# A change to a kernel

A Trainium2 kernel in raw Bass for eight cores. Each change is traced through the code before it is run; then its result is given, and at the end why.

## The inputs

From the reference program:

~~~python
kernel_name = 'mk_macaron_d1_jaxref_1024_5a7643'
def setup_inputs(seed: int = 0):
    np.random.seed(seed)
    _w = jnp.asarray
    def _L0_attn_setup():
        import jax, jax.numpy as jnp
        import numpy as np
        D_MODEL = 1024
        N_HEAD = 16
        HEAD_DIM = D_MODEL // N_HEAD
        LN_EPS = 1e-05
        def _split_heads(y, B, T):
            return y.reshape(B, T, N_HEAD, HEAD_DIM).transpose(1, 0, 2, 3)
        def _layernorm(y, gamma, beta):
            mu = jnp.mean(y, axis=-1, keepdims=True)
            var = jnp.mean(jnp.square(y - mu), axis=-1, keepdims=True)
            return (y - mu) * jax.lax.rsqrt(var + LN_EPS) * gamma + beta
        key = jax.random.key(seed)
        ks = jax.random.split(key, 8)
        B, T = (2, 2048)
        s = 1.0 / np.sqrt(D_MODEL)
        x = jax.random.normal(ks[0], (B, T, D_MODEL), dtype=jnp.float32)
        Wq = jax.random.uniform(ks[1], (D_MODEL, D_MODEL), jnp.float32, -s, s)
        Wk = jax.random.uniform(ks[2], (D_MODEL, D_MODEL), jnp.float32, -s, s)
        Wv = jax.random.uniform(ks[3], (D_MODEL, D_MODEL), jnp.float32, -s, s)
        Wg = jax.random.uniform(ks[4], (D_MODEL, D_MODEL), jnp.float32, -s, s)
        Wo = jax.random.uniform(ks[5], (D_MODEL, D_MODEL), jnp.float32, -s, s)
        gamma = jnp.ones((D_MODEL,), jnp.float32)
        beta = jnp.zeros((D_MODEL,), jnp.float32)
        return {'x': x, 'Wq': Wq, 'Wk': Wk, 'Wv': Wv, 'Wg': Wg, 'Wo': Wo, 'gamma': gamma, 'beta': beta}
    _L0_attn_in = _L0_attn_setup()
    def _L0_ffn_setup():
        import jax, jax.numpy as jnp
        import numpy as np
        DIM = 1024
        def _reference_tuple_inner(x, W_r, W_k, W_v, mu_r, mu_k):
            B, T, C = x.shape
            x_prev = jnp.concatenate([jnp.zeros((B, 1, C), x.dtype), x[:, :-1, :]], axis=1)
            xr = mu_r * x + (1.0 - mu_r) * x_prev
            xk = mu_k * x + (1.0 - mu_k) * x_prev
            r = jax.nn.sigmoid(jnp.einsum('btc,dc->btd', xr, W_r))
            k = jnp.einsum('btc,dc->btd', xk, W_k)
            k_act = jnp.square(jax.nn.relu(k))
            out = r * jnp.einsum('btc,dc->btd', k_act, W_v)
            new_state = x[:, -1, :]
            return (out, new_state)
        key = jax.random.key(seed)
        ks = jax.random.split(key, 6)
        B, T, C = (8, 2048, DIM)
        x = jax.random.normal(ks[0], (B, T, C), dtype=jnp.float32)
        s = 1.0 / np.sqrt(C)
        W_r = jax.random.uniform(ks[1], (C, C), jnp.float32, -s, s)
        W_k = jax.random.uniform(ks[2], (C, C), jnp.float32, -s, s)
        W_v = jax.random.uniform(ks[3], (C, C), jnp.float32, -s, s)
        mu_r = jax.random.uniform(ks[4], (C,), jnp.float32)
        mu_k = jax.random.uniform(ks[5], (C,), jnp.float32)
        return {'x': x, 'W_r': W_r, 'W_k': W_k, 'W_v': W_v, 'mu_r': mu_r, 'mu_k': mu_k}
    _L0_ffn_in = _L0_ffn_setup()
    _d = {
        "L0_attn_x": _L0_attn_in["x"],
        "L0_attn_Wq": _L0_attn_in["Wq"],
        "L0_attn_Wk": _L0_attn_in["Wk"],
        "L0_attn_Wv": _L0_attn_in["Wv"],
        "L0_attn_Wg": _L0_attn_in["Wg"],
        "L0_attn_Wo": _L0_attn_in["Wo"],
        "L0_attn_gamma": _L0_attn_in["gamma"],
        "L0_attn_beta": _L0_attn_in["beta"],
        "L0_ffn_W_r": _L0_ffn_in["W_r"],
        "L0_ffn_W_k": _L0_ffn_in["W_k"],
        "L0_ffn_W_v": _L0_ffn_in["W_v"],
        "L0_ffn_mu_r": _L0_ffn_in["mu_r"],
        "L0_ffn_mu_k": _L0_ffn_in["mu_k"],
    }
    _x0 = _d["L0_attn_x"]
    _d["L0_attn_x"] = jax.random.normal(jax.random.fold_in(jax.random.key(seed), 1), (32, 2048, 1024), dtype=_x0.dtype)
    del _x0
    return _d
~~~

## The kernel

This version passes the check below. Parts that the changes do not touch are left out, as marked.

~~~python
import numpy as np
import concourse.bass as bass
import concourse.mybir as mybir
from concourse.bass_utils import run_bass_kernel_spmd
F32 = mybir.dt.float32
BF16 = mybir.dt.bfloat16
AF = mybir.ActivationFunctionType
ALU = mybir.AluOpType
NCORES = 8
B_PER_CORE = 4
T = 2048
D = 1024
NJ = 8
NG = 16
TW = 512
CT = 128
UP = 130
W_NAMES = ["wr", "wkf", "wvf", "wq", "wk", "wv", "wg", "wo"]
NSTEP = 3 * NG
A0, F2 = NG, 2 * NG
NN = NG * NJ
def is_attn(i):
    return A0 <= i < F2
def lx(i):
    if i <= 17:
        return i
    return 2 * i - 17 if i <= 33 else i + 16
def ly(a):
    return 18 + 2 * a
def ffn_units():
    n, out = 0, {}
    for i in range(NSTEP):
        if not is_attn(i):
            for kind in ("K", "R", "O", "V") if i == F2 else ("K", "R", "V"):
                for m in range(NJ):
                    out[i, kind, m] = n
                    n += 1
    return out
def extras(N):
    a, j = N // NJ, N % NJ
    if j < 4:
        return [("V", NJ * a + 2 * j), ("V", NJ * a + 2 * j + 1)]
    if a >= 1:
        return [("O", NJ * (a - 1) + 2 * (j - 4)), ("O", NJ * (a - 1) + 2 * (j - 4) + 1)]
    return []
def attn_units():
    out = {("G", 0): 0}
    n = 1
    for N in range(NN):
        for key in [("Q", N), ("K", N)] + ([("G", N + 1)] if N + 1 < NN else []) + extras(N):
            out[key] = n
            n += 1
    return out
FU = ffn_units()
AU = attn_units()
FU1 = FU[A0 - 1, "V", NJ - 1] + 1
AU_LAST = [max(n for n in AU.values() if n % 3 == b) // 3 + 1 for b in range(3)]
def tile(j):
    return slice(TW * j, TW * j + TW)
def bt(ap):
    return ap.rearrange("p (b t) -> p b t", b=4)
def build_program():
    nc = bass.Bass("TRN2", target_bir_lowering=False)
    d_x = nc.dram_tensor("x", [NG, NJ, 128, TW], F32, kind="ExternalInput").ap()
    d_w = {n: nc.dram_tensor(n, [D, D], F32, kind="ExternalInput").ap() for n in W_NAMES}
    d_vecs = nc.dram_tensor("vecs", [128, 64], F32, kind="ExternalInput").ap()
    d_maskf = nc.dram_tensor("maskf", [128, 256], F32, kind="ExternalInput").ap()
    d_o = nc.dram_tensor("o", [NG, NJ, 128, TW], F32, kind="ExternalOutput").ap()
    d_x1 = nc.dram_tensor("x1", [NG, NJ, 128, TW], F32, kind="Internal").ap()
    d_x2 = nc.dram_tensor("x2", [NG, NJ, 128, TW], F32, kind="Internal").ap()
    d_ws = {n: nc.dram_tensor(n + "_s", [128, NJ * D], BF16, kind="Internal").ap()
            for n in ["wr", "wkf", "wvf", "wo"]}
    def at(name, width, dtype, offset, parts=128):
        return nc.alloc_sbuf_tensor_at("s_" + name, [parts, width], dtype, offset=offset)
    KB = 1024
    BASE = 16512
    FW = BASE
    AW = FW + 48 * KB
    SH = AW + 80 * KB
    W = [{}, {}]
    for n, name in enumerate(["wkf", "wr", "wvf"]):
        W[0][name] = at("W_" + name, NJ * D, BF16, FW + 16 * KB * n)
    for n, name in enumerate(["wv", "wg", "wq", "wk", "wo"]):
        W[0][name] = at("W_" + name, NJ * D, BF16, AW + 16 * KB * n)
    for n, name in enumerate(["wkf", "wr", "wvf"]):
        W[1][name] = at("W2_" + name, NJ * D, BF16, AW + 16 * KB * n)
    wo_raw = at("wo_raw", NJ * D, BF16, AW + 32 * KB)
    xres = at("xres", NJ * TW, F32, AW + 64 * KB)
    V = at("V", 4 * D, BF16, FW)
# ... lines 90 to 118 left out
    U = at("U", 4 * NJ * UP, BF16, o)
# ... lines 120 to 131 left out
    vecs = at("vecs", 64, F32, o + 512)
# ... lines 133 to 141 left out
    xk, kact, sg = [xk1, xk2], [kact1, kact2], [s1, s2]
    xn, yraw = [xn0, xn1], [yraw0, yraw1]
    Uv = U[:].rearrange("p (r t) -> p r t", t=UP)
    P = [nc.alloc_psum_tensor(f"P{b}", [128, 512], F32) for b in range(8)]
    PS0, PS1, PY, PH, PL = P[3], P[4], P[5], P[6], P[7]
    PSS = [PS0, PS1]
# ... lines 148 to 154 left out
    s_w = [{n: sem(f"w{p}_landed_{n}") for n in names}
           for p, names in enumerate([["wkf", "wr", "wvf", "wq", "wk", "wv", "wg", "wo"], ["wkf", "wr", "wvf"]])]
    s_wst = {n: sem("w_stored_" + n) for n in ["wkf", "wr", "wvf", "wo"]}
    s_wo_raw = sem("wo_raw_landed")
    s_wo_sc = sem("wo_scaled")
# ... lines 160 to 173 left out
    v_cen, v_app = sem("x_centred"), sem("x_normed")
    v_yc, v_yn = sem("y_centred"), sem("y_normed")
    t_k, t_r, t_v = sem("mm_ffn_k"), sem("mm_ffn_r"), sem("mm_ffn_v")
    v_carry, v_d, v_xk, v_xr = sem("carry_ready"), sem("d_ready"), sem("xk_ready"), sem("xr_ready")
    v_kact, v_x = sem("kact_ready"), sem("x_updated")
    t_q, t_kk, t_g, t_vt, t_o = sem("mm_q"), sem("mm_k"), sem("mm_g"), sem("mm_vt"), sem("mm_o")
# ... lines 180 to 186 left out
    s_kt = [sem(f"kT_landed_{s}") for s in range(3)]
    mur1 = lambda j: vecs[:, 32 + j:33 + j]
    muk1 = lambda j: vecs[:, 40 + j:41 + j]
    def phase(i):
        return 0 if i < A0 else 1
    def fidx(i):
        return i if i < A0 else i - NG
    def xsrc(i):
        return (d_x, d_x1, d_x2)[i // NG][i % NG]
    with nc.Block() as block:
        @block.sync
        def sync(e):
            e.dma_start(out=vecs[:, 0:32], in_=d_vecs[:, 0:32]).then_inc(s_vecs, 16)
            def load(i, h):
                e.dma_start(out=xres[:, 2048 * h:2048 * h + 2048].rearrange("p (j w) -> p j w", j=4),
                            in_=xsrc(i)[4 * h:4 * h + 4].rearrange("j p w -> p j w")).then_inc(s_xr[h], 16)
            def ffn(i):
                F = fidx(i)
                dst = (d_x1 if i < A0 else d_o)[i % NG]
                for h in range(2):
                    e.wait_ge(v_x, 4 * F + 2 * h + 2)
                    e.dma_start(out=dst[4 * h:4 * h + 4].rearrange("j p w -> p j w"),
                                in_=xres[:, 2048 * h:2048 * h + 2048].rearrange("p (j w) -> p j w", j=4)
                                ).then_inc(s_xo[h], 16)
                if i + 1 < NSTEP and not is_attn(i + 1):
                    for h in range(2):
                        e.wait_ge(s_xo[h], 16 * (F + 1))
                        load(i + 1, h)
            for h in range(2):
                load(0, h)
            for n in ["wkf", "wr", "wvf"]:
                e.wait_ge(s_w[0][n], 16)
                e.dma_start(out=d_ws[n], in_=W[0][n][:]).then_inc(s_wst[n], 16)
            for i in range(A0):
                ffn(i)
                if i == 4:
                    e.wait_ge(s_wo_sc, 8)
                    e.dma_start(out=d_ws["wo"], in_=wo_raw[:]).then_inc(s_wst["wo"], 16)
            for h in range(2):
                e.wait_ge(s_xo[h], 16 * NG)
            e.wait_ge(s_wst["wo"], 16)
            e.dma_start(out=W[0]["wo"][:], in_=d_ws["wo"]).then_inc(s_w[0]["wo"], 16)
            for N in range(NN):
                n = AU["K", N]
                e.wait_ge(evA[n % 3], n // 3 + 1)
                if N >= 3:
                    e.wait_ge(t_y, N - 2)
                e.dma_start(out=bt(kT[N % 3][:]), in_=k_[N % 3][:], transpose=True).then_inc(s_kt[N % 3], 16)
                if N == NN - 4:
                    e.wait_ge(t_vt, NN)
                    e.wait_ge(s_wst["wkf"], 16)
                    e.dma_start(out=W[1]["wkf"][:], in_=d_ws["wkf"]).then_inc(s_w[1]["wkf"], 16)
            e.wait_ge(t_g, NN)
            e.wait_ge(s_wst["wr"], 16)
            e.dma_start(out=W[1]["wr"][:], in_=d_ws["wr"]).then_inc(s_w[1]["wr"], 16)
            e.wait_ge(t_q, NN)
            e.wait_ge(s_wst["wvf"], 16)
            e.dma_start(out=W[1]["wvf"][:], in_=d_ws["wvf"]).then_inc(s_w[1]["wvf"], 16)
            e.wait_ge(t_o, NN)
            for s in range(4):
# ... lines 247 to 257 left out
        def gpsimd(e):
            def wload(name, dst, s):
                e.dma_start(out=dst.rearrange("p (i e) -> p i e", i=NJ),
                            in_=d_w[name].rearrange("(i p) e -> p i e", p=128)).then_inc(s, 16)
            def xbload(i):
                for h in range(2):
                    if i > 0:
                        e.wait_ge(v_app, 4 * (i - 1) + 2 * h + 2)
                    if i >= F2:
                        for s in range(4):
                            e.wait_ge(s_xao[s], 16 * 2 * (i - F2 + 1))
                    elif i >= A0:
                        e.wait_ge(s_xo[h], 16 * (i - A0 + 1))
                    e.dma_start(out=xb[:, 2048 * h:2048 * h + 2048].rearrange("p (j w) -> p j w", j=4),
                                in_=xsrc(i)[4 * h:4 * h + 4].rearrange("j p w -> p j w")).then_inc(s_xb[h], 16)
            def xaload(z):
                if z >= 4:
                    e.wait_ge(s_xao[z % 4], 16 * (z // 4))
                e.dma_start(out=xa[z % 4][:], in_=d_x1[z // NJ, z % NJ]).then_inc(s_xa[z % 4], 16)
            def xastore(z):
                if z // NJ == NG - 1:
                    n = FU[F2, "O", z % NJ]
                    e.wait_ge(evF[n % 6], n // 6 + 1)
                else:
                    n = AU["O", z]
                    e.wait_ge(evA[n % 3], n // 3 + 1)
                e.dma_start(out=d_x2[z // NJ, z % NJ], in_=xa[z % 4][:]).then_inc(s_xao[z % 4], 16)
            xbload(0)
            wload("wkf", W[0]["wkf"], s_w[0]["wkf"])
            e.dma_start(out=mask[:], in_=d_maskf[:, 0:128]).then_inc(s_mask, 16)
            e.dma_start(out=ident[:], in_=d_maskf[:, 128:256]).then_inc(s_ident, 16)
            wload("wr", W[0]["wr"], s_w[0]["wr"])
            wload("wvf", W[0]["wvf"], s_w[0]["wvf"])
            xbload(1)
            for i in range(A0):
                xbload(i + 2)
                if i == 0:
                    wload("wo", wo_raw, s_wo_raw)
                elif i <= 3:
                    name = ("wk", "wv", "wg")[i - 1]
                    wload(name, W[0][name], s_w[0][name])
                elif i == 6:
                    e.wait_ge(s_wst["wo"], 16)
                    wload("wq", W[0]["wq"], s_w[0]["wq"])
            e.wait_ge(t_v, NJ * NG)
            for n in ["wkf", "wr", "wvf"]:
                e.wait_ge(s_wst[n], 16)
            for z in range(4):
                xaload(z)
            for a in range(NG):
                if a >= 1:
                    for m in range(NJ):
                        z = NJ * (a - 1) + m
                        xastore(z)
                        if m >= 1:
                            xaload(z + 3)
                        if m == 5:
                            xbload(A0 + a + 2)
                    xaload(NJ * a + 3)
                else:
                    xbload(A0 + a + 2)
            for m in range(NJ):
                z = NJ * (NG - 1) + m
# ... lines 321 to 323 left out
            for i in range(F2, NSTEP - 2):
                xbload(i + 2)
        @block.tensor
        def tensor(e):
            def mm(*args, **kw):
                return e.matmul(*args, skip_group_check=True, **kw)
            def col(wt, k, m):
                return wt[:, D * k + 128 * m:D * k + 128 * m + 128]
            def stats(L, src, squares, s_src, src0, s_squares, squares0):
                if L > 0:
                    e.wait_ge(a_rs, L)
                for j in range(NJ):
                    e.wait_ge(s_squares, squares0 + j + 1)
                    if s_src is not None:
                        e.wait_ge(s_src[j // 4], src0)
                    mm(PL[0:1, :], onesneg[:], src[:, tile(j)], start=(j == 0), stop=(j == NJ - 1))
                    i = mm(PL[64:65, :], onespos[:], squares[:, tile(j)], start=(j == 0), stop=(j == NJ - 1),
                           tile_position=(0, 64))
                i.then_inc(t_stat, 1)
            def xstats(i):
                stats(lx(i), xb, xsq, s_xb, 16 * (i + 1), a_xsq, NJ * i)
            def ystats(a):
                stats(ly(a), yraw[a % 2], ysq, None, 0, v_ysq, NJ * a)
            def bcast_mean(L):
                e.wait_ge(a_ems, L + 1)
                e.wait_ge(v_var, L + 1)
                mm(PL[:, :], ones1b[:], ems[:, :], start=True, stop=True).then_inc(t_fb1, 1)
            def bcast_rstd(L):
                e.wait_ge(a_ep_row, L + 1)
                e.wait_ge(a_nm, L + 1)
                mm(PL[:, :], ones1b[:], eps_[:, :], start=True, stop=True).then_inc(t_fb2, 1)
            def fbank(i, kind, m):
                n = FU[i, kind, m]
                if n >= 6:
                    e.wait_ge(evF[n % 6], n // 6)
                if FU1 <= n < FU1 + 6:
                    if n % 6 < 3:
                        e.wait_ge(evA[n % 6], AU_LAST[n % 6])
                    elif n % 6 < 5:
                        e.wait_ge(v_st, 2 * NN)
                    else:
                        e.wait_ge(a_y, NN)
                return P[n % 6]
            def ffn_k(i, m):
                F, wt = fidx(i), W[phase(i)]["wkf"]
                if m == 0 and F % NG == 0:
                    e.wait_ge(s_w[phase(i)]["wkf"], 16)
                p = fbank(i, "K", m)
                for k in range(NJ):
                    if m == 0:
                        e.wait_ge(v_xk, NJ * F + k + 1)
                    n = mm(p[:, :], col(wt, k, m), xk[phase(i)][:, tile(k)], start=(k == 0), stop=(k == NJ - 1))
                n.then_inc(t_k, 1)
            def ffn_r(i, m):
                F, wt = fidx(i), W[phase(i)]["wr"]
                if m == 0 and F % NG == 0:
                    e.wait_ge(s_w[phase(i)]["wr"], 16)
                p = fbank(i, "R", m)
                for k in range(NJ):
                    if m == 0:
                        e.wait_ge(v_xr, NJ * F + k + 1)
                    n = mm(p[:, :], col(wt, k, m), xr[:, tile(k)], start=(k == 0), stop=(k == NJ - 1))
                n.then_inc(t_r, 1)
            def ffn_v(i, m):
                F, wt = fidx(i), W[phase(i)]["wvf"]
                if m == 0 and F % NG == 0:
                    e.wait_ge(s_w[phase(i)]["wvf"], 16)
                p = fbank(i, "V", m)
                for k in range(NJ):
                    if m == 0:
                        e.wait_ge(v_kact, NJ * F + k + 1)
                    n = mm(p[:, :], col(wt, k, m), kact[phase(i)][:, tile(k)], start=(k == 0), stop=(k == NJ - 1))
                n.then_inc(t_v, 1)
            def ffn(i):
                nxt = i + 1 < NSTEP
                for m in range(NJ):
                    ffn_k(i, m)
                    if nxt and m == 0:
                        xstats(i + 1)
                    elif nxt and m == 2:
                        bcast_mean(lx(i + 1))
                    elif nxt and m == 4:
                        bcast_rstd(lx(i + 1))
                for m in range(NJ):
                    ffn_r(i, m)
                if i == 2:
                    e.wait_ge(s_wo_raw, 16)
                    e.wait_ge(s_betab, 1)
                    e.wait_ge(a_rs, lx(i + 1) + 1)
                    for m in range(NJ):
                        for k in range(NJ):
                            n = mm(PL[:, 4 * m:4 * m + 1], col(wo_raw, k, m), betab[:, k:k + 1],
                                   start=(k == 0), stop=(k == NJ - 1))
                    n.then_inc(s_wob_mm, 1)
                for m in range(NJ):
                    ffn_v(i, m)
            def abank(kind, idx):
                n = AU[kind, idx]
                if n >= 3:
                    e.wait_ge(evA[n % 3], n // 3)
                else:
                    e.wait_ge(evF[n], FU1 // 6)
                return P[n % 3]
            def proj(kind, N, w, signal):
                a, j = N // NJ, N % NJ
                if j == 0:
                    e.wait_ge(v_app, 4 * (A0 + a) + 4)
                if N == 0:
                    e.wait_ge(s_w[0][w], 16)
                p = abank(kind, N)
                for k in range(NJ):
                    n = mm(p[:, :], col(W[0][w], k, j), xn[a % 2][:, tile(k)], start=(k == 0), stop=(k == NJ - 1))
                n.then_inc(signal, 1)
            def v_tile(z):
                a, n, b = z // NJ, (z % NJ) // 4, z % 4
                if z == 0:
                    e.wait_ge(s_w[0]["wv"], 16)
                p = abank("V", z)
                for k in range(NJ):
                    i = mm(p[:, :], xn[a % 2][:, TW * k + 128 * b:TW * k + 128 * b + 128],
                           W[0]["wv"][:, D * k + 512 * n:D * k + 512 * n + 512], start=(k == 0), stop=(k == NJ - 1))
                i.then_inc(t_vt, 1)
            def o_tile(z):
                a, m = z // NJ, z % NJ
                if z == 0:
                    e.wait_ge(s_w[0]["wo"], 16)
                if m == 0:
                    e.wait_ge(v_yn, 4 * a + 4)
                p = abank("O", z) if a < NG - 1 else fbank(F2, "O", m)
                for k in range(NJ):
                    n = mm(p[:, :], col(W[0]["wo"], k, m), yraw[a % 2][:, tile(k)], start=(k == 0), stop=(k == NJ - 1))
                n.then_inc(t_o, 1)
# ... lines 456 to 473 left out
            def outputs(N):
# ... lines 475 to 483 left out
                for b in range(4):
                    for hh in range(2):
                        v0 = D * b + 128 * j + 64 * hh
                        i = mm(PY[64 * hh:64 * hh + 64, 128 * b:128 * b + 128], V[:, v0:v0 + 64],
                               st[N % 2][hh][:, 128 * b:128 * b + 128], start=(b == 0), stop=False,
                               tile_position=(0, 64 * hh))
                i.then_inc(t_yi, 1)
                e.wait_ge(v_hp, N + 1)
                e.wait_ge(s_kt[N % 3], 16 * (N // 3 + 1))
                if a < NG - 1:
                    if N > 0:
                        e.wait_ge(v_h, N)
                    mm(PH[:, :], ident[:], hp[N % 3][:], start=True, stop=False)
                    for b in range(4):
                        i = mm(PH[:, 128 * b:128 * b + 128], kT[N % 3][:, 128 * b:128 * b + 128],
                               V[:, D * b + 128 * j:D * b + 128 * j + 128], start=False, stop=(b == 3))
                    i.then_inc(t_h, 1)
                e.wait_ge(t_yi, N + 1)
                for b in range(4):
                    i = mm(PY[:, 128 * b:128 * b + 128], hp[N % 3][:, 128 * b:128 * b + 128],
                           q[N % 3][:, 128 * b:128 * b + 128], start=False, stop=(b == 3))
                i.then_inc(t_y, 1)
            e.wait_ge(s_memset, 7)
            xstats(0)
            bcast_mean(0)
            bcast_rstd(0)
            for i in range(A0):
                ffn(i)
            for n in ["wkf", "wr", "wvf"]:
                e.wait_ge(s_wst[n], 16)
            proj("G", 0, "wg", t_g)
            e.wait_ge(s_ident, 16)
            for N in range(NN):
                a, j = N // NJ, N % NJ
                L = ly(a - 1) if j == 2 else lx(A0 + a + 1)
                ln = (j == 2 and a >= 1) or j == 4
                if ln and j == 2:
                    ystats(a - 1)
                elif ln:
                    xstats(A0 + a + 1)
                proj("Q", N, "wq", t_q)
                if N >= 1:
                    scores(N - 1)
                proj("K", N, "wk", t_kk)
                if ln:
                    bcast_mean(L)
                if N >= 2:
                    outputs(N - 2)
                if N + 1 < NN:
                    proj("G", N + 1, "wg", t_g)
                if ln:
                    bcast_rstd(L)
                for kind, z in extras(N):
                    if kind == "V":
# ... lines 538 to 541 left out
            scores(NN - 1)
            ffn_k(i, 0)
            outputs(NN - 2)
            ffn_k(i, 1)
            outputs(NN - 1)
            ffn_k(i, 2)
            ffn_k(i, 3)
            ystats(NG - 1)
            ffn_k(i, 4)
# ... lines 551 to 569 left out
        def scalar(e):
            def squares(i, j):
                if j % 4 == 0:
                    e.wait_ge(s_xb[j // 4], 16 * (i + 1))
                if j == 0 and i > 0:
                    e.wait_ge(t_stat, lx(i - 1) + 1)
                e.activation(xsq[:, tile(j)], xb[:, tile(j)], AF.Square).then_inc(a_xsq, 1)
            def ln_mean(L):
                e.wait_ge(t_stat, L + 1)
                e.copy(ems[:, :], PL[0:1, :]).then_inc(a_ems, 1)
                e.activation(msq[:, :], PL[0:1, :], AF.Square).then_inc(a_sq, 1)
            def ln_rstd(L):
                e.wait_ge(v_var, L + 1)
                e.activation(msq[:, :], msq[:, :], AF.Ln, bias=epsb[:]).then_inc(a_ln, 1)
                e.wait_ge(a_ln, L + 1)
                e.activation(eps_[:, :], msq[:, :], AF.Exp, scale=-0.5).then_inc(a_ep_row, 1)
            def ln_nm(L, s_before, before):
                if before:
                    e.wait_ge(s_before, before)
                e.wait_ge(t_fb1, L + 1)
                e.copy(nm[:], PL[:, :]).then_inc(a_nm, 1)
            def ln_rs(L):
                e.wait_ge(t_fb2, L + 1)
                e.copy(rs[:], PL[:, :]).then_inc(a_rs, 1)
            def relu(i, m):
                F, n = fidx(i), FU[i, "K", m]
                e.wait_ge(t_k, NJ * F + m + 1)
                if NJ * F + m >= 2:
                    e.wait_ge(v_kact, NJ * F + m - 1)
                e.activation(kr[m % 2][:], P[n % 6][:, :], AF.Relu).then_inc(evF[n % 6], 1)
            def sigmoid(i, m):
                F, n = fidx(i), FU[i, "R", m]
                e.wait_ge(t_r, NJ * F + m + 1)
                if m == 0 and F > 0:
                    e.wait_ge(v_x, 4 * F)
                e.activation(sg[phase(i)][:, tile(m)], P[n % 6][:, :], AF.Sigmoid).then_inc(evF[n % 6], 1)
            def ffn(i):
                nxt = i + 1 < NSTEP
                L = lx(i + 1) if nxt else None
                relu(i, 0)
                if nxt:
                    ln_mean(L)
                relu(i, 1)
                if nxt:
                    ln_rstd(L)
                relu(i, 2)
                if nxt:
                    ln_nm(L, v_app, 4 * (i + 1))
                relu(i, 3)
                relu(i, 4)
                if nxt:
                    ln_rs(L)
                for m in range(5, NJ):
                    relu(i, m)
                for m in range(NJ):
                    sigmoid(i, m)
                if i == 2:
                    e.wait_ge(s_wob_mm, 1)
                    e.copy(wob[:], PL[:, 0:32].rearrange("p (m c) -> p m c", c=4)[:, :, 0]).then_inc(s_wob, 1)
                if i + 2 < NSTEP:
                    for j in range(NJ):
                        squares(i + 2, j)
            def decays(N):
                e.wait_ge(v_M, N + 1)
# ... lines 634 to 647 left out
            def g_evac(N):
                n = AU["G", N]
                e.wait_ge(t_g, N + 1)
                if N > 0:
                    e.wait_ge(a_A, N)
                e.activation(la[:], P[n % 3][:, :], AF.Exp, scale=-1.0).then_inc(evA[n % 3], 1)
                e.wait_ge(evA[n % 3], n // 3 + 1)
                e.activation(la[:], la[:], AF.Ln, bias=oneb[:]).then_inc(a_la, 1)
            def v_evac(z):
                a, half, b = z // NJ, (z % NJ) // 4, z % 4
                n = AU["V", z]
                e.wait_ge(t_vt, z + 1)
                if b == 0 and a > 0:
                    e.wait_ge(t_y, NJ * (a - 1) + 4 * half + 4)
                e.copy(V[:, D * b + 512 * half:D * b + 512 * half + 512], P[n % 3][:, :]).then_inc(evA[n % 3], 1)
            def y_evac(N):
                a, j = N // NJ, N % NJ
                e.wait_ge(t_y, N + 1)
                if a >= 2 and j == 0:
                    e.wait_ge(t_o, NJ * (a - 1))
                e.copy(yraw[a % 2][:, tile(j)], PY[:, :]).then_inc(a_y, 1)
            e.wait_ge(s_vecs, 16)
            e.copy(betab[:], vecs[:, 24:32]).then_inc(s_betab, 1)
            e.wait_ge(s_memset, 7)
            for j in range(NJ):
                squares(0, j)
            ln_mean(0)
            ln_rstd(0)
            ln_nm(0, None, 0)
            ln_rs(0)
            for j in range(NJ):
                squares(1, j)
            for i in range(A0):
                ffn(i)
            g_evac(0)
            for N in range(NN):
                a, j = N // NJ, N % NJ
                L = ly(a - 1) if j == 2 else lx(A0 + a + 1)
                ln = (j == 2 and a >= 1) or j == 4
                decays(N)
                if N >= 1 and extras(N - 1) and extras(N - 1)[1][0] == "V":
                    v_evac(extras(N - 1)[1][1])
                if ln:
                    ln_mean(L)
                if ln:
                    ln_rstd(L)
                if N >= 2:
                    y_evac(N - 2)
                if ln and j == 2:
                    ln_nm(L, v_app, 4 * (A0 + a) + 4)
                elif ln:
                    ln_nm(L, v_yn, 4 * a)
                if N + 1 < NN:
                    g_evac(N + 1)
                if ln:
                    ln_rs(L)
                if extras(N) and extras(N)[0][0] == "V":
                    v_evac(extras(N)[0][1])
                if j < 4 and a >= 1:
                    squares(A0 + a + 1, 2 * j)
                    squares(A0 + a + 1, 2 * j + 1)
            i = F2
            L = ly(NG - 1)
            relu(i, 0)
            y_evac(NN - 2)
            relu(i, 1)
            y_evac(NN - 1)
            relu(i, 2)
            relu(i, 3)
            ln_mean(L)
            relu(i, 4)
            ln_rstd(L)
            relu(i, 5)
            ln_nm(L, v_app, 4 * (i + 1))
# ... lines 722 to 727 left out
            L = lx(i + 1)
# ... lines 729 to 737 left out
        def vector(e):
            def var(L):
                e.wait_ge(a_sq, L + 1)
                e.tensor_tensor(msq[:, :], PL[64:65, :], msq[:, :], ALU.subtract).then_inc(v_var, 1)
            def two(buf, p):
                return buf[:, 1024 * p:1024 * p + 1024].rearrange("p (r w) -> p r w", r=2)
            def row(buf):
                return buf[:].unsqueeze(1).to_broadcast([128, 2, TW])
            def x_centre(i, p):
                if p == 0:
                    e.wait_ge(a_nm, lx(i) + 1)
                e.tensor_tensor(two(xb, p), two(xb, p), row(nm), ALU.add).then_inc(v_cen, 1)
            def u_carry(i):
                e.tensor_copy(Uv[:, :, 1], Uv[:, :, UP - 1]).then_inc(v_carry, 1)
            def u_norm(i, p):
                if p == 0:
                    e.wait_ge(a_rs, lx(i) + 1)
                    if fidx(i) > 0:
                        e.wait_ge(v_carry, fidx(i))
                e.wait_ge(v_cen, 4 * i + p + 1)
                e.tensor_tensor(Uv[:, 8 * p:8 * p + 8, 2:UP].rearrange("p (j b) t -> p j b t", b=4),
                                two(xb, p).rearrange("p j (b t) -> p j b t", b=4),
                                row(rs).rearrange("p j (b t) -> p j b t", b=4), ALU.mult).then_inc(v_app, 1)
            def u_diff(i, p):
                e.wait_ge(v_app, 4 * i + p + 1)
                e.tensor_tensor(dd[:, 1024 * p:1024 * p + 1024].rearrange("p (r t) -> p r t", t=CT),
                                Uv[:, 8 * p:8 * p + 8, 2:UP], Uv[:, 8 * p:8 * p + 8, 1:UP - 1],
                                ALU.subtract).then_inc(v_d, 1)
            def mix_k(i, j):
                e.wait_ge(v_d, 4 * fidx(i) + j // 2 + 1)
                e.scalar_tensor_tensor(bt(xk[phase(i)][:, tile(j)]), bt(dd[:, tile(j)]), muk1(j),
                                       Uv[:, 4 * j:4 * j + 4, 2:UP], ALU.mult, ALU.add).then_inc(v_xk, 1)
            def mix_r(i, j):
                e.scalar_tensor_tensor(bt(xr[:, tile(j)]), bt(dd[:, tile(j)]), mur1(j),
                                       Uv[:, 4 * j:4 * j + 4, 2:UP], ALU.mult, ALU.add).then_inc(v_xr, 1)
            def square_k(i, m):
                n = FU[i, "K", m]
                e.wait_ge(evF[n % 6], n // 6 + 1)
                e.tensor_tensor(kact[phase(i)][:, tile(m)], kr[m % 2][:], kr[m % 2][:], ALU.mult).then_inc(v_kact, 1)
            def gate(i, m):
                F, n = fidx(i), FU[i, "V", m]
                e.wait_ge(t_v, NJ * F + m + 1)
                if m == 0:
                    r = FU[i, "R", NJ - 1]
                    e.wait_ge(evF[r % 6], r // 6 + 1)
                if m % 2 == 0 and 4 * F + m // 2 > 0:
                    e.wait_ge(v_x, 4 * F + m // 2)
                e.scalar_tensor_tensor(tr[:, tile(m % 2)], P[n % 6][:, :], 0.5, sg[phase(i)][:, tile(m)],
                                       ALU.mult, ALU.mult).then_inc(evF[n % 6], 1)
            def residual(i, p):
                F = fidx(i)
                if p % 2 == 0:
                    e.wait_ge(s_xr[p // 2], 16 * (F + 1))
                for m in (2 * p, 2 * p + 1):
                    n = FU[i, "V", m]
                    e.wait_ge(evF[n % 6], n // 6 + 1)
                e.tensor_tensor(xres[:, 1024 * p:1024 * p + 1024], xres[:, 1024 * p:1024 * p + 1024], tr[:],
                                ALU.add).then_inc(v_x, 1)
            def x_norm(i, p):
                if p == 0:
                    e.wait_ge(a_rs, lx(i) + 1)
                e.wait_ge(v_cen, 4 * i + p + 1)
                e.tensor_tensor(two(xn[i % 2], p), two(xb, p), row(rs), ALU.mult).then_inc(v_app, 1)
            def ffn_tail(i):
                ffn_next = i + 1 < NSTEP and not is_attn(i + 1)
                if ffn_next:
                    for p in range(4):
                        u_norm(i + 1, p)
                    for p in range(4):
                        u_diff(i + 1, p)
                    for j in range(NJ):
                        mix_k(i + 1, j)
                elif i + 1 < NSTEP:
                    for p in range(4):
                        x_norm(i + 1, p)
                for p in range(4):
                    gate(i, 2 * p)
                    gate(i, 2 * p + 1)
                    residual(i, p)
            def ffn(i):
                nxt = i + 1 < NSTEP
                ffn_next = nxt and not is_attn(i + 1)
                for j in range(3):
                    mix_r(i, j)
                square_k(i, 0)
                mix_r(i, 3)
                mix_r(i, 4)
                if nxt:
                    var(lx(i + 1))
                square_k(i, 1)
                mix_r(i, 5)
                square_k(i, 2)
                mix_r(i, 6)
                mix_r(i, 7)
                if ffn_next:
                    u_carry(i + 1)
                square_k(i, 3)
                if nxt:
                    x_centre(i + 1, 0)
                square_k(i, 4)
                if nxt:
                    x_centre(i + 1, 1)
                    x_centre(i + 1, 2)
                square_k(i, 5)
                if nxt:
                    x_centre(i + 1, 3)
                square_k(i, 6)
                square_k(i, 7)
                if i == 2:
                    e.wait_ge(s_wob_mm, 1)
                    for k in range(NJ):
                        e.tensor_single_scalar(wo_raw[:, D * k:D * k + D], wo_raw[:, D * k:D * k + D],
                                               vecs[:, 16 + k:17 + k], ALU.mult).then_inc(s_wo_sc, 1)
                ffn_tail(i)
            def scan(N):
                e.wait_ge(a_la, N + 1)
                if N > 0:
                    e.wait_ge(a_A, N)
                e.tensor_tensor_scan(lam[:], resetm[:], la[:], 0.0, ALU.mult, ALU.add).then_inc(v_lam, 1)
                e.wait_ge(v_lam, N + 1)
                e.tensor_tensor(bt(la[:]), bt(lam[:]), bt(lam[:])[:, :, 63:64].to_broadcast([128, 4, CT]),
                                ALU.subtract).then_inc(v_M, 1)
            def scale_q(N):
                n = AU["Q", N]
                e.wait_ge(t_q, N + 1)
                if N >= 3:
                    e.wait_ge(t_y, N - 2)
                e.wait_ge(a_epos, N + 1)
                e.tensor_tensor(q[N % 3][:], P[n % 3][:, :], ep[:], ALU.mult).then_inc(evA[n % 3], 1)
            def scale_k(N):
                n = AU["K", N]
                e.wait_ge(t_kk, N + 1)
                e.wait_ge(a_eneg, N + 1)
                e.tensor_tensor(k_[N % 3][:], P[n % 3][:, :], em[:], ALU.mult).then_inc(evA[n % 3], 1)
            def scale_h(N):
                j = N % NJ
                e.wait_ge(a_A, N + 1)
                if N >= NJ:
                    e.wait_ge(v_h, N - NJ + 1)
                else:
                    e.wait_ge(v_zero, 3)
                if N >= 3:
                    e.wait_ge(t_y, N - 2)
                e.tensor_tensor(bt(hp[N % 3][:]), bt(hst[:, tile(j)]),
                                A1[:, 4 * (N % 2):4 * (N % 2) + 4].unsqueeze(2).to_broadcast([128, 4, CT]),
                                ALU.mult).then_inc(v_hp, 1)
            def mask_s(N):
                for hh in range(2):
                    if hh == 0:
                        e.wait_ge(t_s, N + 1)
                        if N >= 2:
                            e.wait_ge(t_y, N - 1)
                    e.tensor_tensor(bt(st[N % 2][hh][:]), bt(PSS[hh][:, :]),
                                    mask[:].unsqueeze(1).to_broadcast([128, 4, CT]), ALU.mult).then_inc(v_st, 1)
            def update_h(N):
                j = N % NJ
                if N // NJ < NG - 1:
                    e.wait_ge(t_h, N + 1)
                    e.tensor_tensor(hst[:, tile(j)].rearrange("p (r c) -> p r c", c=64),
                                    PH[:, :].rearrange("p (r c) -> p r c", c=64),
                                    A2[:, 8 * (N % 3):8 * (N % 3) + 8].unsqueeze(2).to_broadcast([128, 8, 64]),
                                    ALU.mult).then_inc(v_h, 1)
            def square_y(N):
                a, j = N // NJ, N % NJ
                e.wait_ge(a_y, N + 1)
                if j == 0 and a > 0:
                    e.wait_ge(t_stat, ly(a - 1) + 1)
                e.tensor_tensor(ysq[:, tile(j)], yraw[a % 2][:, tile(j)], yraw[a % 2][:, tile(j)],
                                ALU.mult).then_inc(v_ysq, 1)
            def y_centre(a, p):
                if p == 0:
                    e.wait_ge(a_nm, ly(a) + 1)
                e.tensor_tensor(two(yraw[a % 2], p), two(yraw[a % 2], p), row(nm), ALU.add).then_inc(v_yc, 1)
            def y_norm(a, p):
                if p == 0:
                    e.wait_ge(a_rs, ly(a) + 1)
                e.wait_ge(v_yc, 4 * a + p + 1)
                e.tensor_tensor(two(yraw[a % 2], p), two(yraw[a % 2], p), row(rs), ALU.mult).then_inc(v_yn, 1)
            def o_add(z):
                m = z % NJ
                n = AU["O", z] if z // NJ < NG - 1 else FU[F2, "O", m]
                p, ev = (P[n % 3], evA[n % 3]) if z // NJ < NG - 1 else (P[n % 6], evF[n % 6])
                e.wait_ge(t_o, z + 1)
                e.wait_ge(s_xa[z % 4], 16 * (z // 4 + 1))
                e.scalar_tensor_tensor(xa[z % 4][:], p[:, :], wob[:, m:m + 1], xa[z % 4][:],
                                       ALU.add, ALU.add).then_inc(ev, 1)
            e.memset(onesneg[:], -1.0 / 1024).then_inc(s_memset, 1)
            e.memset(onespos[:], 1.0 / 1024).then_inc(s_memset, 1)
            e.memset(ones1b[:], 1.0).then_inc(s_memset, 1)
            e.memset(epsb[:], 1e-5).then_inc(s_memset, 1)
            e.memset(oneb[:], 1.0).then_inc(s_memset, 1)
            e.memset(A2[:], 0.0).then_inc(s_memset, 1)
            e.memset(Uv[:, :, 0:2], 0.0).then_inc(s_memset, 1)
            e.memset(resetm[:], 1.0).then_inc(s_memset, 1)
            e.wait_ge(s_memset, 8)
            e.memset(bt(resetm[:])[:, :, 0:1], 0.0).then_inc(s_memset, 1)
            e.wait_ge(s_vecs, 16)
            e.tensor_scalar(vecs[:, 32:48], vecs[:, 0:16], 1.0, -1.0, ALU.mult, ALU.add).then_inc(s_mum1, 1)
            e.wait_ge(s_mum1, 1)
            var(0)
            for p in range(4):
                x_centre(0, p)
            for p in range(4):
                u_norm(0, p)
            for p in range(4):
                u_diff(0, p)
            for j in range(NJ):
                mix_k(0, j)
            for i in range(A0):
                ffn(i)
            for n in ["wkf", "wr", "wvf"]:
                e.wait_ge(s_wst[n], 16)
            for hh in range(2):
                e.wait_ge(evF[3 + hh], FU1 // 6)
                e.memset(PSS[hh][:, :], 0.0).then_inc(v_zero, 1)
            e.memset(hst[:], 0.0).then_inc(v_zero, 1)
            e.wait_ge(s_memset, 9)
            scan(0)
            e.wait_ge(s_mask, 16)
            e.wait_ge(s_wob, 1)
            for N in range(NN):
                a, j = N // NJ, N % NJ
                if N >= 1 and extras(N - 1) and extras(N - 1)[1][0] == "O":
                    o_add(extras(N - 1)[1][1])
                if j == 3 and a >= 1:
                    for p in range(4):
                        y_norm(a - 1, p)
                if N >= 1:
                    mask_s(N - 1)
                if j == 2 and a >= 1:
                    var(ly(a - 1))
                elif j == 4:
                    var(lx(A0 + a + 1))
                scale_q(N)
                scale_h(N)
                if j == 6:
                    for p in range(4):
                        if a < NG - 1:
                            x_norm(A0 + a + 1, p)
                        else:
                            u_norm(F2, p)
# ... lines 979 to 1035 left out
def make_maskf():
    tri = np.triu(np.ones((CT, CT), dtype=np.float32))
    return np.ascontiguousarray(np.concatenate([tri, np.eye(CT, dtype=np.float32)], axis=1))
def host_pre(xc):
    v = xc.reshape(B_PER_CORE, NG, CT, NJ, 128)
    v = v.transpose(1, 3, 4, 0, 2)
    return np.ascontiguousarray(v.reshape(NG, NJ, 128, TW))
def host_post(oc):
    v = oc.reshape(NG, NJ, 128, B_PER_CORE, CT)
    v = v.transpose(3, 0, 4, 1, 2)
    return np.ascontiguousarray(v.reshape(B_PER_CORE, T, D))
# ... lines 1047 to 1056 left out
    vecs = np.zeros((128, 64), dtype=np.float32)
# ... lines 1058 to 1062 left out
def kernel(**inputs):
    x, wT, vecs = prep_inputs(**inputs)
    nc = build_program()
    maskf = make_maskf()
    in_maps = [{"x": host_pre(x[B_PER_CORE * c:B_PER_CORE * (c + 1)]), "vecs": vecs, "maskf": maskf, **wT}
               for c in range(NCORES)]
    res = run_bass_kernel_spmd(nc, in_maps, core_ids=list(range(NCORES)))
    return np.concatenate([host_post(np.asarray(r["o"], np.float32))
                           for r in res.results], axis=0)
~~~

## The check

Each version is built for the chip and then run in the instruction-level simulator with its race detector on. The run must end, and the outputs must be finite and agree with the reference within bounds. A version can fail by a data race, a semaphore race, a deadlock, NaN or inf, wrong values, a read of memory that it has not written, or a refusal by the build. The simulator fills memory that was never written with NaN and refuses most reads of bytes that still belong to an earlier tile.

## Change 1, to the kernel above

~~~diff
--- before.py
+++ after.py
@@ -212,14 +212,15 @@
                     for h in range(2):
                         e.wait_ge(s_xo[h], 16 * (F + 1))
                         load(i + 1, h)
+            e.wait_ge(s_w[0]["wvf"], 16)
             for h in range(2):
                 load(0, h)
-            for n in ["wkf", "wr", "wvf"]:
-                e.wait_ge(s_w[0][n], 16)
-                e.dma_start(out=d_ws[n], in_=W[0][n][:]).then_inc(s_wst[n], 16)
             for i in range(A0):
                 ffn(i)
-                if i == 4:
+                if 3 <= i <= 5:
+                    n = ("wkf", "wr", "wvf")[i - 3]
+                    e.dma_start(out=d_ws[n], in_=W[0][n][:]).then_inc(s_wst[n], 16)
+                if i == 10:
                     e.wait_ge(s_wo_sc, 8)
                     e.dma_start(out=d_ws["wo"], in_=wo_raw[:]).then_inc(s_wst["wo"], 16)
             for h in range(2):
@@ -284,19 +285,19 @@
                 e.dma_start(out=d_x2[z // NJ, z % NJ], in_=xa[z % 4][:]).then_inc(s_xao[z % 4], 16)
             xbload(0)
             wload("wkf", W[0]["wkf"], s_w[0]["wkf"])
+            xbload(1)
+            wload("wr", W[0]["wr"], s_w[0]["wr"])
+            wload("wvf", W[0]["wvf"], s_w[0]["wvf"])
             e.dma_start(out=mask[:], in_=d_maskf[:, 0:128]).then_inc(s_mask, 16)
             e.dma_start(out=ident[:], in_=d_maskf[:, 128:256]).then_inc(s_ident, 16)
-            wload("wr", W[0]["wr"], s_w[0]["wr"])
-            wload("wvf", W[0]["wvf"], s_w[0]["wvf"])
-            xbload(1)
             for i in range(A0):
                 xbload(i + 2)
                 if i == 0:
                     wload("wo", wo_raw, s_wo_raw)
-                elif i <= 3:
-                    name = ("wk", "wv", "wg")[i - 1]
+                elif 6 <= i <= 8:
+                    name = ("wk", "wv", "wg")[i - 6]
                     wload(name, W[0][name], s_w[0][name])
-                elif i == 6:
+                elif i == 12:
                     e.wait_ge(s_wst["wo"], 16)
                     wload("wq", W[0]["wq"], s_w[0]["wq"])
             e.wait_ge(t_v, NJ * NG)
@@ -394,6 +395,26 @@
                         e.wait_ge(v_kact, NJ * F + k + 1)
                     n = mm(p[:, :], col(wt, k, m), kact[phase(i)][:, tile(k)], start=(k == 0), stop=(k == NJ - 1))
                 n.then_inc(t_v, 1)
+            def ffn_first():
+                e.wait_ge(s_w[0]["wkf"], 16)
+                for k in range(NJ):
+                    e.wait_ge(v_xk, k + 1)
+                    for m in range(6):
+                        n = mm(P[m][:, :], col(W[0]["wkf"], k, m), xk[0][:, tile(k)],
+                               start=(k == 0), stop=(k == NJ - 1))
+                        if k == NJ - 1:
+                            n.then_inc(t_k, 1)
+                xstats(1)
+                ffn_k(0, 6)
+                ffn_k(0, 7)
+                for m in range(NJ):
+                    ffn_r(0, m)
+                    if m == 1:
+                        bcast_mean(lx(1))
+                    elif m == 3:
+                        bcast_rstd(lx(1))
+                for m in range(NJ):
+                    ffn_v(0, m)
             def ffn(i):
                 nxt = i + 1 < NSTEP
                 for m in range(NJ):
@@ -507,7 +528,8 @@
             xstats(0)
             bcast_mean(0)
             bcast_rstd(0)
-            for i in range(A0):
+            ffn_first()
+            for i in range(1, A0):
                 ffn(i)
             for n in ["wkf", "wr", "wvf"]:
                 e.wait_ge(s_wst[n], 16)
@@ -603,6 +625,23 @@
                 if m == 0 and F > 0:
                     e.wait_ge(v_x, 4 * F)
                 e.activation(sg[phase(i)][:, tile(m)], P[n % 6][:, :], AF.Sigmoid).then_inc(evF[n % 6], 1)
+            def ffn_first():
+                for m in range(6):
+                    relu(0, m)
+                ln_mean(lx(1))
+                relu(0, 6)
+                relu(0, 7)
+                ln_rstd(lx(1))
+                sigmoid(0, 0)
+                sigmoid(0, 1)
+                ln_nm(lx(1), v_app, 4)
+                sigmoid(0, 2)
+                sigmoid(0, 3)
+                ln_rs(lx(1))
+                for m in range(4, NJ):
+                    sigmoid(0, m)
+                for j in range(NJ):
+                    squares(2, j)
             def ffn(i):
                 nxt = i + 1 < NSTEP
                 L = lx(i + 1) if nxt else None
@@ -677,7 +716,8 @@
             ln_rs(0)
             for j in range(NJ):
                 squares(1, j)
-            for i in range(A0):
+            ffn_first()
+            for i in range(1, A0):
                 ffn(i)
             g_evac(0)
             for N in range(NN):
@@ -814,6 +854,20 @@
                     gate(i, 2 * p)
                     gate(i, 2 * p + 1)
                     residual(i, p)
+            def ffn_first():
+                for j in range(4):
+                    mix_r(0, j)
+                for m in range(6):
+                    square_k(0, m)
+                var(lx(1))
+                for j in range(4, NJ):
+                    mix_r(0, j)
+                square_k(0, 6)
+                square_k(0, 7)
+                u_carry(1)
+                for p in range(4):
+                    x_centre(1, p)
+                ffn_tail(0)
             def ffn(i):
                 nxt = i + 1 < NSTEP
                 ffn_next = nxt and not is_attn(i + 1)
@@ -843,11 +897,11 @@
                     x_centre(i + 1, 3)
                 square_k(i, 6)
                 square_k(i, 7)
-                if i == 2:
+                if 3 <= i < 3 + NJ:
+                    k = i - 3
                     e.wait_ge(s_wob_mm, 1)
-                    for k in range(NJ):
-                        e.tensor_single_scalar(wo_raw[:, D * k:D * k + D], wo_raw[:, D * k:D * k + D],
-                                               vecs[:, 16 + k:17 + k], ALU.mult).then_inc(s_wo_sc, 1)
+                    e.tensor_single_scalar(wo_raw[:, D * k:D * k + D], wo_raw[:, D * k:D * k + D],
+                                           vecs[:, 16 + k:17 + k], ALU.mult).then_inc(s_wo_sc, 1)
                 ffn_tail(i)
             def scan(N):
                 e.wait_ge(a_la, N + 1)
@@ -939,11 +993,11 @@
                 x_centre(0, p)
             for p in range(4):
                 u_norm(0, p)
-            for p in range(4):
                 u_diff(0, p)
-            for j in range(NJ):
-                mix_k(0, j)
-            for i in range(A0):
+                mix_k(0, 2 * p)
+                mix_k(0, 2 * p + 1)
+            ffn_first()
+            for i in range(1, A0):
                 ffn(i)
             for n in ["wkf", "wr", "wvf"]:
                 e.wait_ge(s_wst[n], 16)
~~~

### Trace

1. Hunks in order.
 - Sync start: a wait on `s_w[0]["wvf"]` goes before `load(0, h)`. The three `d_ws` stores move to i = 3, 4, 5, and the `wo` store from i == 4 to i == 10.
 - Gpsimd start: `xbload(1)` moves ahead of the `wr` and `wvf` loads, and mask and ident go after them. The wk, wv, wg loads move to i = 6..8 and wq to i == 12.
 - Tensor: new `ffn_first` using banks P[0..5], PL, `t_k`, `evF`. The main loop starts at 1.
 - Scalar: new `ffn_first` with relu, sigmoid, ln steps and `squares(2, j)`.
 - Vector: new `ffn_first`. The `wo_raw` scaling is spread over i = 3..10, one k each. The block-0 u_diff and mix_k are interleaved with u_norm.

2. Sync start. Can `wait_ge(s_w[0]["wvf"], 16)` close a cycle? The wvf load is queued on gpsimd behind `xbload(1)`, which waits `v_app` 2 and then 4. `v_app` comes from `u_norm(0, p)`, which needs `a_rs` 1, hence xb of block 0 and `s_vecs`. The vecs DMA is issued before the new wait, and nothing in that chain reads `xres`. The first reader of `xres` is `residual(0, 0)`, which waits `s_xr`. The wait is met.

3. Moved weight stores. The removed loop waited `s_w[0][n]` for wkf and wr as well; who orders those now? The wkf store follows `ffn(3)` on sync, which waits `v_x` 16. That count follows gates waiting `t_v`, raised by matmuls issued after the tensor queue waited `s_w[0]["wkf"]` (in the new `ffn_first`) and `s_w[0]["wr"]` (in `ffn_r(0, 0)`, where F % 16 == 0). wvf is waited directly. Before the FW region is reused, tensor, gpsimd and vector still wait `s_wst[n]` 16, and each store adds 16 once. The loads into `W[1]` wait `s_wst` too. Ordered at both ends.

4. `wo` path. Tensor at i == 2 reads unscaled `wo_raw`, then raises `s_wob_mm`. Vector scales k = i - 3 for i = 3..10, each after `wait_ge(s_wob_mm, 1)`. That makes 8 increments of `s_wo_sc`, the eighth in `ffn(10)` ahead of `ffn_tail(10)`. Sync waits 8 after its `ffn(10)`, so the store sees all eight slices. wq shares bytes AW + 32 KB with `wo_raw`, and its load at i == 12 waits `s_wst["wo"]` 16. That store is issued after sync's block 10 and depends on nothing gpsimd issues after its i == 12 wait. Each k occurs exactly once, so no slice is scaled twice.

5. wk, wv, wg now load at i = 6..8. Their regions AW + 48 KB, AW and AW + 16 KB received these weights earlier in the passing code. `proj` and `v_tile` wait `s_w[0][w]` at first use. A later load only shortens occupancy. The lines that place some SBUF buffers are left out, but no offset changes.

6. Tensor `ffn_first`, first trips. k = 0 waits `v_xk` 1 and writes P[0..5] with start set; k = 7 stops each and raises `t_k` 1..6 in m order. Can six open groups clear each other's bits? The Trainium skill's PSUM page says a first matmul clears bits only over its own bank and the quadrants it writes, and here each group has its own bank. FU[0, "K", m] = m, so bank m agrees with `P[n % 6]` in relu. The same skill's TensorE page states that matmuls complete in program order, so `t_k` == m + 1 means bank m is finished.

7. Banks afterwards. `ffn_k(0, 6)` has n = 6 and waits evF[0] ≥ 1 (relu 0); m = 7 waits evF[1] ≥ 1. R is n = 8..15: n = 8 waits evF[2] ≥ 1, n = 12 waits evF[0] ≥ 2 (relu 6), n = 14 waits evF[2] ≥ 2 (sigmoid 0). V is n = 16..23: n = 16 waits evF[4] ≥ 2 (sigmoid 2, n = 10). Each successive increment of one evF follows a matmul that waited for the previous one, so scalar and vector increments cannot swap.

8. Deadlock test of the first block.
 - Tensor: K0..5, stats(1), K6, K7, R0, R1, bcast_mean, R2, R3, bcast_rstd, R4..7, V.
 - Scalar: relu 0..5, ln_mean, relu 6, 7, ln_rstd, sig 0, 1, ln_nm, sig 2, 3, ln_rs, sig 4..7, squares(2).
 - Vector: mix_r 0..3, square 0..5, var, mix_r 4..7, square 6, 7, u_carry, x_centre, tail.
 
 stats(1) needs `a_rs` 1 and `a_xsq` 9..16, from `squares(1, j)` issued before scalar's `ffn_first`; its xb load waits only `v_app` 4. ln_mean needs `t_stat` 2, then var needs `a_sq` 2. R0 needs `v_xr` 8, which vector reaches after var, and var needs nothing from R0.
 
 relu 6 needs `v_kact` 5 and relu 7 needs 6, both from squares 0..5. bcast_mean needs `a_ems` 2 and `v_var` 2, both already reached. ln_nm needs `t_fb1` 2, after R1, which needs only `evF` counts already available. bcast_rstd needs `a_ep_row` 2 and `a_nm` 2, ahead of sig 2 on scalar. x_centre needs `a_nm` 2. `squares(2, 0)` needs xb of block 2, whose load needs `v_app` 6, from `u_norm(1)` after `a_rs` 2. Every edge points backward.

9. PL. stats(1) writes it after `a_rs` 1, scalar reads row 0 and raises `a_sq`, vector reads row 64 after that, and bcast_mean waits `v_var`. bcast_rstd waits `a_nm`. No two engines meet in that bank.

10. Can `mix_k(1, j)` overwrite `xk` while K6 or K7 still reads it? It comes after `square_k(0, 7)`, which waits evF[1] ≥ 2 from relu 7, which waits `t_k` 8. Likewise `square_k(1)` writes `kact` after gate(0, 7) waited `t_v` 8, and `mix_r(1)` writes `xr` after the same gates. All closed by printed waits.

11. Same-engine reads on vector. The VectorE page warns that a read after write there needs a wait.
 - The interleaved start keeps them: `u_diff(0, p)` waits `v_app` p + 1, and `mix_k(0, 2p)` waits `v_d` p + 1. mix_r has no wait of its own but follows `mix_k(0, 7)`, which waited `v_d` 4.
 - u_carry reads a column covered by `u_diff`'s `v_app` 4. `u_norm(1, 0)` waits `v_carry` 1 and `v_cen` 5.
 - Column 1 of Uv was zeroed before `wait_ge(s_memset, 8)`.

12. xb and row buffers. `xbload(1)` overwrites xb after `v_app`, hence after block 0's stats, centring and norm. `nm` is rewritten after `v_app` 4. `rs` is rewritten after a broadcast that waited `a_nm`, so after the same count. `xsq` for block 2 waits `t_stat` 2. mask and ident are still waited before use (`s_mask`, `s_ident`).

13. Weighing. No fault was found. The riskiest new access is the k-outer accumulation in six banks, together with the reuse of `xk` by `mix_k(1, j)`; `square_k(0, 7)`'s wait on evF[1] closes the latter. The next riskiest is the wkf and wr store without a direct wait, closed by the `v_x` chain. The arithmetic is unchanged, so the forecast is a pass.

Verdict before the run: it passes the check (chance of passing: 93 in 100).

### Result

The version passed the check. It also gave the right result on a Trainium2 chip.

## Why change 1 passed

A near version deadlocked:

~~~text
DeadlockException: Deadlock detected!
simulate(): machine quiescent with 5 timeline(s) still parked — deadlock:
  Core 0: ACT waits for DVE, DVE waits for ACT.
  Core 0: ACT is stuck at I-23080 (EventSemaphore, just before kernel.py:621): kact_ready (Sem170) is 2 and must be >= 3. DVE I-28048 (TensorTensor, kernel.py:816) would add 1, but comes 3 instructions after I-28045, where DVE is stuck; 253 more instructions would add to it.
[cut]
~~~

From that version to this one:

~~~diff
--- before.py
+++ after.py
@@ -858,9 +858,7 @@
                 for j in range(4):
                     mix_r(0, j)
-                square_k(0, 0)
-                square_k(0, 1)
+                for m in range(6):
+                    square_k(0, m)
                 var(lx(1))
-                for m in range(2, 6):
-                    square_k(0, m)
                 for j in range(4, NJ):
                     mix_r(0, j)
~~~

The easiest place to break was the cycle between the scalar and vector versions of `ffn_first`. Scalar issues `relu(0, 0)` to `relu(0, 5)` before `ln_mean(lx(1))`. For m >= 2, `relu(0, m)` waits `e.wait_ge(v_kact, NJ * F + m - 1)`, so relu 4 needs 3 and relu 5 needs 4. `var(lx(1))` waits `a_sq` 2, which `ln_mean` raises only after all six relus.

The version holds because `for m in range(6): square_k(0, m)` stands before `var(lx(1))`. Each square waits only for its own relu, so `v_kact` reaches 6 without anything after `ln_mean`.

The near version put two squares before `var` and four after. `v_kact` stopped at 2, relu 4 needed 3, so `ln_mean` never issued and `var` never passed. The message says this: kact_ready "is 2 and must be >= 3", and the TensorTensor I-28048 that would add 1 comes 3 instructions after I-28045, where DVE is stuck. The message does not name these calls, but the printed order does: after the second square come `var`'s wait, its subtract, the `evF` wait of `square_k(0, 2)` and that square's multiply. The multiply is the next instruction to raise `v_kact`, so it is I-28048, and I-28045, three before it, is `var`'s wait.

The deciding rule comes from the code's waits and in-order issue on each queue. The Trainium skill's PSUM page calls both engine queues strict FIFO.

The trace in hindsight. Step 8 decided it: it set the three engine orders side by side and found every edge pointing backward. Step 8 is incomplete. It counts `v_kact` for relu 6 and relu 7, needing 5 and 6, but not for relu 2 to 5, needing 1 to 4, and the near version stopped on one of those, relu 4's wait for 3. Step 13 then ranked the six-bank accumulation and the reuse of `xk` as riskiest, not this cycle. Step 5 relies partly on left-out buffer lines and says so. The pass, in the simulator and on the chip, settles that the new starting order ends and gives right values.

To carry over. When a block is reordered across two engines that hand buffers back and forth, count every wait of the reuse guard for each trip, here `relu` against `square_k`, before any wait that depends on the last of those trips.
